# A change to a kernel

A Trainium2 kernel in raw Bass. Each change is traced through the code before it is run; then its result is given, and at the end why.

## The inputs

From the reference program:

~~~python
kernel_name = 'mk_flamingo_gated_d2_seqx_r4_84d505'
~~~

The reference program's inputs, by name, type and shape:

~~~text
x: float32 [2, 512, 1024]
ctx_4096: float32 [2, 1024, 1024]
g_xattn: float32 [2]
g_ffn: float32 [2]
L0_xattn_x1_scale: float32 [1]
L0_xattn_x1_zp: float32 [1]
L0_xattn_x2_scale: float32 [1]
L0_xattn_x2_zp: float32 [1]
L0_ffn_W_base: float32 [1024, 1024]
L0_ffn_b_base: float32 [1024]
L0_ffn_enc0: float32 [32, 1024]
L0_ffn_enc1: float32 [8, 1024]
L0_ffn_coefs0: float32 [3, 1024, 32]
L0_ffn_coefs1: float32 [3, 1024, 8]
L0_ffn_mask0: bool [3, 1024, 32]
L0_ffn_mask1: bool [3, 1024, 8]
L1_xattn_Wq: float32 [1536, 1024]
L1_xattn_Wk: float32 [384, 1024]
L1_xattn_Wv: float32 [384, 1024]
L1_xattn_Wo: float32 [1024, 1536]
L1_ffn_router_weight: float32 [64, 1024]
L1_ffn_router_bias: float32 [64]
L1_ffn_expert_bias: float32 [64, 1024]
~~~

## The kernel

This version passes the check below. Parts that the changes do not touch are left out, as marked.

~~~python
from contextlib import ExitStack
import concourse.bass as bass
from concourse import mybir
from concourse.alu_op_type import AluOpType as ALU
ACT = mybir.ActivationFunctionType
F32 = mybir.dt.float32
F16 = mybir.dt.float16
U8 = mybir.dt.uint8
I32 = mybir.dt.int32
AX = mybir.AxisListType.X
P = 128
D = 1024
NC = D // P
B, QL, CTX = 2, 512, 1024
NT = B * QL // P
TPB = QL // P
SL = CTX + QL
NS = SL // P
KV, G, HD = 4, 4, 96
KVD = KV * HD
QG = G * HD
# ... lines 22 to 27 stand in the diff
MID = 128.0
QMAX = 255.0
WS = 64.0
SCALE = 1.0 / float(HD) ** 0.5
RING = 4
LAG = 3
NSB = SL // 512
# ... lines 35 to 37 left out
PT = 4
HSLAB = 2 * NC * P
HI, LO = 0, 1
def flamingo(nc, x_d, ctx_d, ctx_t_d, par_d, ident_d, wk_d, wv_d, wq_d, wo_d, wb_d, bb_d, ft_d,
             coef_d, mask_d, enc_d, rw_d, rb_d, eb_d, out_d):
    with ExitStack() as ctx:
        def sb(name, shape, dt):
            return ctx.enter_context(nc.sbuf_tensor(name, shape, dt))
        def sem(name):
            return ctx.enter_context(nc.semaphore(name))
        x_res = sb("x_res", [P, NT * D], F32)
        ln_t = sb("ln_t", [P, NT * HSLAB], F16)
        stage = sb("stage", [P, RING, D], F32)
        region_w = sb("region_w", [P, 4 * NC * KVD], F16)
        region_o = sb("region_o", [P, 6176], F16)
# ... lines 53 to 57 left out
        p32 = sb("p32", [P, 2, SL], F32)
        def view(region, start, n, dt=F16):
            per = 2 if (dt == F32 and region.dtype == F16) else 1
            v = region[:, start:start + n * per]
            return v.bitcast(F32) if per == 2 else v
        wk = view(region_w, 0, 2 * NC * KVD).rearrange("p (h c n) -> p h c n", h=2, c=NC)
        wv = view(region_w, 2 * NC * KVD, 2 * NC * KVD).rearrange("p (h c n) -> p h c n", h=2, c=NC)
        wq = wk
# ... lines 66 to 73 stand in the diff
        q_head = view(region_c, 0, 8192).rearrange("p (b g h s) -> p b g h s", b=2, g=G, h=2)
        pt_hi = view(region_c, 8192, PT * SL).rearrange("p (r n q) -> p r n q", r=PT, n=NS)
        o_tok = view(region_c, 8192 + PT * SL, 2 * QG, F32).rearrange("p (r n) -> p r n", r=2)
        pt_lo = view(region_o, 0, PT * SL).rearrange("p (r n q) -> p r n q", r=PT, n=NS)
        p_hi = region_b[:, 0:SL].bitcast(F16).rearrange("p (r s) -> p r s", r=2)
        q2 = region_q[:, :]
# ... lines 80 to 88 left out
        q1_buf = region_s[:, :].rearrange("p (b d) -> p b d", b=2)
        bc_buf = region_b[:, :].rearrange("p (b d) -> p b d", b=2)
        w_land = view(region_q, 0, 2 * NC * KVD, F32).rearrange("p (w c n) -> p w c n", w=2, c=NC)
        coef = view(region_q, 4 * NC * KVD, NC * R * E, F32).rearrange("p (n e) -> p n e", e=E)
        mask_words = region_q[:, 15000:15000 + NC * R * E // 2].bitcast(I32)
        mask = region_q[:, 15000:15000 + NC * R * E // 2].bitcast(U8).rearrange("p (n e) -> p n e", e=E)
# ... lines 95 to 102 left out
        ident = sb("ident", [P, P], F32)
        ident_h = sb("ident_h", [P, P], F16)
        ones_h = sb("ones_h", [P, P], F16)
        par = sb("par", [P, 8], F32)
        tg = sb("tg", [P, 4], F32)
        sc = sb("sc", [P, 16], F32)
        w_sum = sb("w_sum", [P, NC, R], F32)
# ... lines 110 to 137 left out
        ps = ctx.enter_context(nc.psum_tensor("ps", [P, 8, 512], F32))
        S1, Z1, S2, Z2 = 4, 5, 6, 7
        RS1, RS2, ALPHA, CC, CR, CK, TGW, D1, D2, TMP = range(10)
        k_dram = nc.dram_tensor("k_scratch", (B, 2, KVD, SL), F16).ap()
        v_dram = nc.dram_tensor("v_scratch", (B, KV, P, NS, VW), F16).ap()
        par_ld, x_ld, id_ld, small_ld, enc_ld, bb_ld, rb_ld = (
            sem(n) for n in ("par_ld", "x_ld", "id_ld", "small_ld", "enc_ld", "bb_ld", "rb_ld"))
# ... lines 145 to 151 stand in the diff
        k_ready, k_hi_ok, k_lo_ok = sem("k_ready"), sem("k_hi_ok"), sem("k_lo_ok")
        v_ready, v_hi_ok, v_lo_ok = sem("v_ready"), sem("v_hi_ok"), sem("v_lo_ok")
        kv_stored = sem("kv_stored")
        bn_step, bn_go, ln_var, ln_pow, ln_ok = sem("bn_step"), sem("bn_go"), sem("ln_var"), sem("ln_pow"), sem("ln_ok")
# ... lines 156 to 163 stand in the diff
        y2_ok, y3_ok = sem("y2_ok"), sem("y3_ok")
        cast_hi, cast_lo = sem("cast_hi"), sem("cast_lo")
        turned = [sem(f"turned{r}") for r in range(4)]
        ff_ready, ff_ok = sem("ff_ready"), sem("ff_ok")
        k_ld = [sem(f"k_ld{b}") for b in range(B)]
        v_ld = [sem(f"v_ld{b}") for b in range(B)]
        q_ld = [sem(f"q_ld{b}") for b in range(B)]
# ... lines 171 to 188 left out
        def cols(t, start, n):
            return t[:, bass.ds(start, n)]
        def x_tile(i, start=0, n=D):
            return cols(x_res, i * D + start, n)
        def slab(i, h):
            return cols(ln_t, i * HSLAB + h * NC * P, NC * P)
# ... lines 195 to 197 left out
        def bank(i, n=512, m=P):
            return ps[0:m, i, 0:n]
        def wide(i, dt=F32):
            if dt == F16:
                return ps[:, i, :].bitcast(F16)
            return ps[:, i:i + 2, :].rearrange("p b n -> p (b n)")
        def split_passes(a, b):
            return ((a(HI), b(HI)), (a(HI), b(LO)), (a(LO), b(HI)))
# ... lines 206 to 209 left out
        LN1, LN2, LN3, LN4 = 0, NT, 2 * NT, 3 * NT
# ... lines 211 to 248 left out
        def use(m, r):
            return 16 * (m // r + 1)
        block = ctx.enter_context(nc.Block())
        @block.sync
        def _(sp):
            def ring(s, dst, src, used=None, count=0):
                if used is not None:
                    sp.wait_ge(used, count)
                sp.dma_start(dst, src).then_inc(ld[s], 16)
            def pair(s, n):
                return stage[:, s, 0:2 * n].rearrange("p (c n) -> p c n", c=2)
            def load_ctx_t(t, used=None, count=0, pieces=range(RING)):
                b, half = t // 2, t % 2
                src = ctx_t_d[b].rearrange("(c p) s -> p c s", p=P)
                for s in pieces:
                    ring(s, pair(s, QL), src[:, 2 * s:2 * s + 2, half * QL:(half + 1) * QL], used, count + s)
            def load_ctx(b, part):
                for n in range(part * RING, (part + 1) * RING):
                    used, count = (n_done, NC * b + n - RING + 1) if part else (c_split, RING * (2 * b + 1) + n + 1)
                    ring(n % RING, stage[:, n % RING, :], ctx_d[b, n * P:(n + 1) * P, :], used, count)
            def load_x(b):
                for k in range(TPB):
                    i = TPB * b + k
                    sp.dma_start(x_tile(i), x_d[i * P:(i + 1) * P, :]).then_inc(x_ld, 16)
            def store_kv(t, b, s0):
                sp.wait_ge(k_lo_ok, NJ * (t + 1))
                for h in (HI, LO):
                    dst = k_dram[b, h].rearrange("(j p) s -> p j s", p=P)[:, :, s0:s0 + QL]
                    sp.dma_start(dst, k_out[:, :, h, :]).then_inc(kv_stored, 16)
                sp.wait_ge(v_lo_ok, 4 * (t + 1))
                dst = v_dram[b].rearrange("k p s w -> p k s w")[:, :, s0 // P:s0 // P + 4, :]
                sp.dma_start(dst, v_out[:, :, :, :]).then_inc(kv_stored, 16)
            def store_k(b):
                sp.wait_ge(k_lo_ok, NJ * (5 + b))
# ... lines 283 to 295 stand in the diff
            load_x(0)
            load_ctx_t(1, c_split, 1)
# ... lines 298 to 321 stand in the diff
            sp.wait_ge(xc_ok, NT)
            sp.dma_start(bias_rows, bb_d).then_inc(bb_ld, 16)
            def load_wq(g, s):
                sp.wait_ge(w_split, wo_n(g - 1) + s + 1 if g else 0)
                ring(s, pair(s, QG), wq_d[g * P:(g + 1) * P, 2 * s:2 * s + 2, :])
            def load_wo(g, s):
                sp.wait_ge(w_split, wq_n(g) + s + 1 if g else W_E + s + 1)
# ... lines 329 to 437 left out
            sp.wait_ge(out_st, 16 * NT)
        @block.tensor
        def _(pe):
            def passes(out, pairs, first, last):
                for n, (a, b) in enumerate(pairs):
                    ins = nc.tensor.matmul(out, a, b, start=first and n == 0, stop=last and n == len(pairs) - 1)
# ... lines 444 to 525 stand in the diff
                for half in range(2):
                    for c in range(NC):
                        ins = nc.tensor.matmul(bank(2 * (i % 2) + half), cols(ln_t, i * HSLAB + c * P, P),
                                               cols(q2, (i // TPB * NC + c) * D + half * 512, 512),
                                               start=c == 0, stop=c == NC - 1)
                    ins.then_inc(xa_ready, 1)
            def ffn_half(i, half):
# ... lines 533 to 536 left out
                for c in range(NC):
                    ins = passes(bank(4 + half),
# ... lines 539 to 760 left out
        def _(act):
            def copy(out, in_):
                return nc.scalar.activation(out, in_, ACT.Copy)
            def affine(out, in_, scale, bias):
                return nc.scalar.activation(out, in_, ACT.Identity, scale=scale, bias=bias)
            def keys(t):
                if t > 0:
                    act.wait_ge(kv_stored, 48 * t)
                for j in range(NJ):
                    act.wait_ge(k_ready, NJ * t + j + 1)
                    copy(k_out[:, j, HI, :], bank(j)).then_inc(k_hi_ok, 1)
            def values(t, tt):
                act.wait_ge(v_ready, 4 * t + tt + 1)
                copy(v_out[:, :, tt, 0:HD], bank(3 + tt % 2, KVD).rearrange("p (k d) -> p k d", k=KV)
                     ).then_inc(v_hi_ok, 1)
# ... lines 776 to 780 left out
            def split_kv_weights(w, s):
                act.wait_ge(w_ld[w][s], 16)
                cs = slice(2 * s, 2 * s + 2)
                copy((wk, wv)[w][:, HI, cs, :], w_land[:, w, cs, :]).then_inc(w_hi, 1)
            def split_ctx(t, pieces=range(RING)):
                if t >= 2:
                    act.wait_ge(v_ready, 4 * (t - 1))
                for s in pieces:
                    act.wait_ge(ld[s], 16 * (CY_B + 4 * (t // 2) + t % 2 + 1))
                    copy(ctx_t[:, t % 2, 2 * s:2 * s + 2, HI, :],
                         stage[:, s, :].rearrange("p (c n) -> p c n", c=2)).then_inc(c_hi, 1)
            def scale_ctx(b, n):
                s = n % RING
                act.wait_ge(ld[s], 16 * (CY_B + 4 * b + 2 + n // RING + 1))
                affine(stage[:, s, :], stage[:, s, :], sc[:, RS2:RS2 + 1], par[:, Z2:Z2 + 1]).then_inc(n_aff, 1)
            def scale_x(i):
                if i >= 2:
                    act.wait_ge(q1_ok, i - 1)
                y = y_buf[:, i % 2, :]
                normalise(y, i, LN1).then_inc(y1_ok, 1)
                act.wait_ge(y1_ok, i + 1)
                affine(y, y, sc[:, RS1:RS1 + 1], par[:, Z1:Z1 + 1]).then_inc(t1_ok, 1)
# ... lines 803 to 862 stand in the diff
            act.wait_ge(bb_ld, 16)
            nc.scalar.activation(bias_rows, bias_rows, ACT.Copy, scale=tg[:, 2:3]).then_inc(bias_ok, 1)
            def take_high(n, y):
                if n >= 4:
                    act.wait_ge(turned[n % 4], landed(n - 4))
                copy(cast[:, n % 4, HI, :], y).then_inc(cast_hi, 1)
            def norm2(i, last):
# ... lines 870 to 872 left out
                normalise(y, i, LN2).then_inc(y2_ok, 1)
# ... lines 874 to 1017 left out
        def _(dve):
            def minus(out, a, b):
                return nc.vector.tensor_tensor(out, a, b, ALU.subtract)
            def stats(i, ln):
                n = ln + i
                dve.sem_inc(bn_go, 1)
                for half in range(2):
                    ins = nc.vector.bn_stats(bn[:, half, :], x_tile(i, half * 512, 512))
# ... lines 1026 to 1031 left out
                nc.vector.tensor_scalar(cols(var_c, n, 1), mv[:, 1:2], EPS, None, ALU.add).then_inc(ln_var, 1)
            def keys(t):
                for j in range(NJ):
                    dve.wait_ge(k_hi_ok, NJ * t + j + 1)
                    minus(k_out[:, j, LO, :], bank(j), k_out[:, j, HI, :]).then_inc(k_lo_ok, 1)
            def values(t, tt):
                dve.wait_ge(v_hi_ok, 4 * t + tt + 1)
                minus(v_out[:, :, tt, HD:VW], bank(3 + tt % 2, KVD).rearrange("p (k d) -> p k d", k=KV),
                      v_out[:, :, tt, 0:HD]).then_inc(v_lo_ok, 1)
            def col(i):
                return sc[:, i:i + 1]
            def scalar(i, out, in_, s1, s2, op0, op1=ALU.bypass):
# ... lines 1044 to 1065 stand in the diff
                nc.vector.tensor_scalar(stage[:, s, :], stage[:, s, :], 0.0, QMAX, ALU.max, ALU.min
                                        ).then_inc(n_clip, 1)
                dve.wait_ge(n_clip, NC * b + n + 1)
                nc.vector.tensor_scalar(cols(q2, (NC * b + n) * D, D), stage[:, s, :], MAGIC, MAGIC + MID,
                                        ALU.add, ALU.subtract).then_inc(n_done, 1)
            def quant_x(i):
                y, q = y_buf[:, i % 2, :], q1_buf[:, i % 2, :]
                dve.wait_ge(t1_ok, i + 1)
# ... lines 1074 to 1126 stand in the diff
                for half in range(2):
                    part = stage[:, s, half * 512:(half + 1) * 512]
                    dve.wait_ge(dl_ready, 2 * c + half + 1)
                    nc.vector.scalar_tensor_tensor(part, part, WS, bank((4, 6)[c % 2] + half), ALU.mult, ALU.add
                                                   ).then_inc(we_sum, 1)
            def add_cross(i):
                dve.wait_ge(xc_ok, i + 1)
                for half in range(2):
                    xh = x_tile(i, half * 512, 512)
# ... lines 1136 to 1141 stand in the diff
                dve.wait_ge(cast_hi, n + 1)
                minus(cast[:, n % 4, LO, :], y, cast[:, n % 4, HI, :]).then_inc(cast_lo, 1)
            def take_low2(i):
                take_low(N_Y2[i], y_buf[:, i % 2, :])
            def take_low3(i):
                take_low(N_Y3[i], y3_buf)
            for i in range(NT // 2):
# ... lines 1149 to 1161 stand in the diff
                xh = x_tile(i, half * 512, 512)
                dve.wait_ge(ff_ready, 2 * i + half + 1)
                nc.vector.scalar_tensor_tensor(xh, bank(4 + half), col(TGW), xh, ALU.mult, ALU.add
# ... lines 1165 to 1350 left out
        def _(pool):
            def tt(out, a, b, op):
                return nc.gpsimd.tensor_tensor(out, a, b, op)
            def deviations(i, ln):
                n = ln + i
                pool.wait_ge(ln_var, n + 1)
# ... lines 1357 to 1387 stand in the diff
                pool.wait_ge(y2_ok, i + 1)
                tt(x_tile(i), x_tile(i), bias_rows, ALU.add).then_inc(xbias_ok, 1)
                deviations(i, LN3)
            def take_low_o(k):
                pool.wait_ge(o_hi_ok, k + 1)
                tt(o_cast[:, LO, :], o_tok[:, k % 2, :], o_cast[:, HI, :], ALU.subtract).then_inc(o_lo_ok, 1)
# ... lines 1394 to 1401 left out
            def split_wo(n, s):
                pool.wait_ge(w_hi, n + 1)
                cs = slice(s * 256, (s + 1) * 256)
# ... lines 1405 to 1446 left out
def kernel(x, ctx_4096, g_xattn, g_ffn, L0_xattn_x1_scale, L0_xattn_x1_zp, L0_xattn_x2_scale, L0_xattn_x2_zp,
# ... lines 1448 to 1454 left out
    def by_chunk(w):
        return c(w.reshape(NC, P, -1).transpose(1, 0, 2))
    def rows(v):
        return c(np.broadcast_to(v.reshape(1, -1), (P, v.size)))
    o = np.arange(D)
    table = np.zeros((D, D))
    table[0] = 1 / np.sqrt(D)
    for k in range(1, D // 2):
# ... lines 1463 to 1469 stand in the diff
    wq = L1_xattn_Wq.T.reshape(NC, P, KV, QG).transpose(2, 1, 0, 3).reshape(KV * P, NC, QG)
    wo = L1_xattn_Wo.T.reshape(KV, NJ, P, D).transpose(0, 2, 1, 3).reshape(KV * P, NJ, D)
    host = {
        "x": c(x.reshape(B * QL, D)),
# ... lines 1474 to 1478 left out
        "wk": by_chunk(L1_xattn_Wk.T),
        "wv": by_chunk(L1_xattn_Wv.T),
        "wq": c(wq),
# ... lines 1482 to 1488 stand in the diff
        "rw": by_chunk(L1_ffn_router_weight.T),
        "rb": rows(L1_ffn_router_bias),
# ... lines 1491 to 1493 left out
    aps = [nc.dram_tensor(f"{name}_in", a.shape, I32 if name == "mask" else F32, kind="ExternalInput").ap()
           for name, a in host.items()]
# ... lines 1496 to 1499 left out
~~~

## The check

Each version is built for the chip and then run in the instruction-level simulator with its race detector on. The run must end, and the outputs must be finite and agree with the reference within bounds. A version can fail by a data race, a semaphore race, a deadlock, NaN or inf, wrong values, a read of memory that it has not written, or a refusal by the build. The simulator fills memory that was never written with NaN and refuses most reads of bytes that still belong to an earlier tile.

## Change 1, to the kernel above

~~~diff
--- before.py
+++ after.py
@@ -22,6 +22,7 @@
 NJ = QG // P
 VW = 2 * HD
 E, R = 3, 40
+R2, RK = 64, 104
 NE, TOP = 64, 8
 EPS = 1e-5
 MAGIC = 1.5 * 2.0 ** 23
@@ -66,8 +67,11 @@
         wo = view(region_w, 2 * NC * KVD, 2 * NJ * D).rearrange("p (h j n) -> p h j n", h=2, j=NJ)
         k_out = view(region_o, 0, NJ * 2 * QL).rearrange("p (j h s) -> p j h s", j=NJ, h=2)
         v_out = view(region_o, NJ * 2 * QL, KV * 4 * VW).rearrange("p (k t w) -> p k t w", k=KV, t=4)
-        enc_f = view(region_o, 0, D, F32)
-        enc = view(region_o, 2 * D, 2 * D).rearrange("p (h d) -> p h d", h=2)
+        low = p32[:, :, :].rearrange("p r s -> p (r s)")
+        enc_f = low[:, 0:D]
+        enc = low[:, D:2 * D].bitcast(F16).rearrange("p (h d) -> p h d", h=2)
+        csum = low[:, 2 * D:2 * D + D // 2].bitcast(F16)
+        w_hl = low[:, 5 * D // 2:5 * D // 2 + NC * RK // 2].bitcast(F16).rearrange("p (c m) -> p c m", c=NC)
         u_t = view(region_o, 4 * D, 2 * D).rearrange("p (h o) -> p h o", h=2)
         ctx_t = view(region_c, 0, 16384).rearrange("p (b c h s) -> p b c h s", b=2, c=NC, h=2)
         w_eff = view(region_c, 0, 16384).rearrange("p (h c n) -> p h c n", h=2, c=NC)
@@ -145,7 +149,7 @@
         ld = [sem(f"ld{s}") for s in range(RING)]
         w_ld = [[sem(f"{w}_ld{s}") for s in range(RING)] for w in ("wk", "wv")]
         const_ok, half_ok, tanh_ok, scal_step, scal_ok = (sem(n) for n in ("const_ok", "half_ok", "tanh_ok", "scal_step", "scal_ok"))
-        wsum_step, wsum_ok = sem("wsum_step"), sem("wsum_ok")
+        wsum_step, wsum_hi, wsum_ok = sem("wsum_step"), sem("wsum_hi"), sem("wsum_ok")
         w_hi, w_split = sem("w_hi"), sem("w_split")
         c_hi, c_split = sem("c_hi"), sem("c_split")
         n_aff, n_clip, n_done = sem("n_aff"), sem("n_clip"), sem("n_done")
@@ -156,8 +160,12 @@
         y1_ok, t1_ok, q1_clip, q1_ok, rowq_ok, beta_ok = (
             sem(n) for n in ("y1_ok", "t1_ok", "q1_clip", "q1_ok", "rowq_ok", "beta_ok"))
         xb_ok, xc_ok = sem("xb_ok"), sem("xc_ok")
-        tq_ready, tq_ok, cs_ready, cs_ok = (sem(n) for n in ("tq_ready", "tq_ok", "cs_ready", "cs_ok"))
-        f_used, u_hi, u_lo, enc_hi, enc_ok = (sem(n) for n in ("f_used", "u_hi", "u_lo", "enc_hi", "enc_ok"))
+        tx_ld = [sem(f"tx_ld{r}") for r in range(2)]
+        csum_step, csum_ok, cs_ready, cs_ok = (sem(n) for n in ("csum_step", "csum_ok", "cs_ready", "cs_ok"))
+        f_used, u_zero, u_hi, u_lo, low_zero, enc_hi, enc_ok = (
+            sem(n) for n in ("f_used", "u_zero", "u_hi", "u_lo", "low_zero", "enc_hi", "enc_ok"))
+        c0_ld, w0_ld, c0_hi, w0_hi, c0_lo, w0_lo = (
+            sem(n) for n in ("c0_ld", "w0_ld", "c0_hi", "w0_hi", "c0_lo", "w0_lo"))
         dl_ready, we_sum, we_hi, we_ok = (sem(n) for n in ("dl_ready", "we_sum", "we_hi", "we_ok"))
         bias_ok, xbias_ok = sem("bias_ok"), sem("xbias_ok")
         xa_ready, xa_ok = sem("xa_ready"), sem("xa_ok")
@@ -283,13 +291,24 @@
                 for h in (HI, LO):
                     dst = k_dram[b, h].rearrange("(j p) s -> p j s", p=P)[:, :, CTX:SL]
                     sp.dma_start(dst, k_out[:, :, h, :]).then_inc(k4_st, 16)
-            sp.dma_start(par[:, :], par_d).then_inc(par_ld, 16)
             def load_w(w, w_d, s):
                 cs = slice(2 * s, 2 * s + 2)
                 sp.dma_start(w_land[:, w, cs, :], w_d[:, cs, :]).then_inc(w_ld[w][s], 16)
-            for s in range(RING):
+            def turn_x(i):
+                sp.wait_ge(q1_ok, i + 1)
+                sp.dma_start_transpose(slab(i, HI).rearrange("p (c k) -> p c k", c=NC), q1_buf[:, i % 2, :]
+                                       ).then_inc(tx_ld[i % 2], 16)
+            def load_ft(n, used, count):
+                ring(n % RING, stage[:, n % RING, :], ft_d[:, n, :], used, count)
+            chunks = ctx_t_d[0].rearrange("(c p) s -> p c s", p=P)
+            sp.dma_start(stage[:, 0, 0:QL], chunks[:, 0, 0:QL]).then_inc(c0_ld, 16)
+            sp.dma_start(w_land[:, 0, 0, :], wk_d[:, 0, :]).then_inc(w0_ld, 16)
+            sp.dma_start(par[:, :], par_d).then_inc(par_ld, 16)
+            sp.dma_start(stage[:, 0, QL:2 * QL], chunks[:, 1, 0:QL]).then_inc(ld[0], 16)
+            sp.dma_start(w_land[:, 0, 1, :], wk_d[:, 1, :]).then_inc(w_ld[0][0], 16)
+            for s in range(1, RING):
+                load_ctx_t(0, pieces=(s,))
                 load_w(0, wk_d, s)
-                load_ctx_t(0, pieces=(s,))
             for s in range(RING):
                 load_w(1, wv_d, s)
             sp.dma_start(ident[:, :], ident_d).then_inc(id_ld, 16)
@@ -298,24 +317,32 @@
             sp.dma_start(coef, coef_d).then_inc(small_ld, 16)
             sp.dma_start(mask_words, mask_d).then_inc(small_ld, 16)
             sp.dma_start(rb[:, :], rb_d).then_inc(rb_ld, 16)
-            sp.wait_ge(x_ld, 16 * TPB)
+            load_ctx(0, 0)
+            turn_x(0)
+            turn_x(1)
+            load_ctx(0, 1)
+            store_kv(0, 0, 0)
             load_x(1)
-            load_ctx(0, 0)
-            store_kv(0, 0, 0)
-            load_ctx(0, 1)
+            sp.wait_ge(low_zero, 2)
+            sp.dma_start(enc_f[0:R, :], enc_d).then_inc(enc_ld, 16)
+            sp.dma_start(enc_f[R2:RK, :], enc_d).then_inc(enc_ld, 16)
+            turn_x(2)
             load_ctx_t(2, n_done, RING + 1)
+            turn_x(3)
+            load_ctx_t(3, c_split, 2 * RING + 1)
             store_kv(1, 0, QL)
-            load_ctx_t(3, c_split, 2 * RING + 1)
+            turn_x(4)
+            turn_x(5)
             load_ctx(1, 0)
+            load_ctx(1, 1)
             store_kv(2, 1, 0)
-            load_ctx(1, 1)
-            for n in range(NC):
-                if n == RING:
-                    store_kv(3, 1, QL)
-                    sp.wait_ge(kv_stored, 4 * 48)
-                    sp.dma_start(enc_f[0:R, :], enc_d).then_inc(enc_ld, 16)
-                used, count = (n_done, NC + RING + n + 1) if n < RING else (f_used, n - RING + 1)
-                ring(n % RING, stage[:, n % RING, :], ft_d[:, n, :], used, count)
+            turn_x(6)
+            for n in range(RING):
+                load_ft(n, n_done, NC + RING + n + 1)
+            turn_x(7)
+            store_kv(3, 1, QL)
+            for n in range(RING, NC):
+                load_ft(n, f_used, n - RING + 1)
             for n in range(NC):
                 used, count = (f_used, RING + n + 1) if n < RING else (we_ok, n - RING + 1)
                 ring(n % RING, stage[:, n % RING, :], wb_d[n * P:(n + 1) * P, :], used, count)
@@ -444,82 +471,97 @@
                 return ins
             def by_tile(out):
                 return out.rearrange("p (t k) -> p t k", t=TPB)
-            def project_k(t, chunk_wait, x_of, shape=lambda out: out, waits=True):
-                if waits:
+            def project_k(t, chunk_wait, x_of, shape=lambda out: out, chunks=range(NC)):
+                if t > 0:
                     pe.wait_ge(k_lo_ok, NJ * t)
-                for c in range(NC):
+                for c in chunks:
                     chunk_wait(c)
                     for j in range(NJ):
                         ins = passes(shape(bank(j)), split_passes(lambda h: wk[:, h, c, j * P:(j + 1) * P],
                                                                   lambda h: x_of(c, h)), c == 0, c == NC - 1)
                         if c == NC - 1:
                             ins.then_inc(k_ready, 1)
-            def project_v(t, tt, tile_of, between=lambda c: None, waits=True):
-                if waits or tt > 1:
+            def first_keys():
+                for n, (hw, hx) in enumerate(((HI, HI), (LO, HI), (HI, LO))):
+                    if n == 0:
+                        pe.wait_ge(c0_hi, 1)
+                        pe.wait_ge(w0_hi, 1)
+                    elif n == 1:
+                        pe.wait_ge(w0_lo, 1)
+                    else:
+                        pe.wait_ge(c0_lo, 1)
+                    for j in range(NJ):
+                        nc.tensor.matmul(bank(j), wk[:, hw, 0, j * P:(j + 1) * P], ctx_t[:, 0, 0, hx, :],
+                                         start=n == 0, stop=False)
+            def project_v(t, tt, tile_of, chunk_wait=lambda c: None):
+                if t > 0 or tt > 1:
                     pe.wait_ge(v_lo_ok, 4 * t + max(0, tt - 1))
                 for c in range(NC):
+                    chunk_wait(c)
                     ins = passes(bank(3 + tt % 2, KVD), split_passes(lambda h: tile_of(c, h), lambda h: wv[:, h, c, :]),
                                  c == 0, c == NC - 1)
-                    if c == NC - 1:
-                        ins.then_inc(v_ready, 1)
-                    between(c)
-            def transpose_q1(i, k):
-                pe.wait_ge(const_ok, 2)
-                pe.wait_ge(q1_ok, i + 1)
-                for c in range(NC):
-                    ins = nc.tensor.transpose(wide((5, 7)[k % 2], F16)[:, c * P:(c + 1) * P],
-                                              q1_buf[:, k % 2, c * P:(c + 1) * P], ident_h[:, :])
-                ins.then_inc(tq_ready, 1)
-            with pe.Fori(0, B) as b:
+                ins.then_inc(v_ready, 1)
+            def column_sums(b):
+                pe.wait_ge(csum_ok, b + 1)
+                if b > 0:
+                    pe.wait_ge(cs_ok, 2 * b)
                 for half in range(2):
-                    t = 2 * b + half
-                    def chunk(c):
-                        if c % 2 == 0:
-                            pe.wait_ge(w_split, c // 2 + 1)
-                            pe.wait_ge(c_split, RING * t + c // 2 + 1)
-                    project_k(t, chunk, lambda c, h: ctx_t[:, half, c, h, :], waits=half > 0)
-                    pe.wait_ge(w_split, 2 * RING)
-                    for tt in range(TPB):
-                        project_v(t, tt, lambda c, h: ctx_t[:, half, c, h, tt * P:(tt + 1) * P], waits=half > 0)
-                    for k in (2 * half, 2 * half + 1):
-                        if half > 0:
-                            pe.wait_ge(tq_ok, TPB * b + 2)
-                        transpose_q1(TPB * b + k, k)
-                pe.wait_ge(n_done, NC * (b + 1))
-                for half in range(2):
-                    if half == 1:
-                        pe.wait_ge(tq_ok, TPB * (b + 1))
-                    for c in range(NC):
-                        ins = nc.tensor.matmul(bank(6 + half), ones_h[:, :],
-                                               cols(q2, b * NC * D + c * D + half * 512, 512),
-                                               start=c == 0, stop=c == NC - 1)
-                    ins.then_inc(cs_ready, 1)
-                pe.wait_ge(v_lo_ok, 2 * TPB * (b + 1))
+                    nc.tensor.matmul(bank(6 + half), ones_h[:, :], csum[:, half * 512:(half + 1) * 512],
+                                     start=True, stop=True).then_inc(cs_ready, 1)
+            def keys_landed(t):
+                def wait(c):
+                    if c % 2 == 0 or c == 1 and t == 0:
+                        pe.wait_ge(w_split, c // 2 + 1)
+                        pe.wait_ge(c_split, RING * t + c // 2 + 1)
+                return wait
+            def values_landed(c):
+                if c % 2 == 0:
+                    pe.wait_ge(w_split, RING + c // 2 + 1)
+            for t in range(4):
+                half = t % 2
+                if t == 0:
+                    first_keys()
+                project_k(t, keys_landed(t), lambda c, h: ctx_t[:, half, c, h, :], chunks=range(1 if t == 0 else 0, NC))
+                if t == 2:
+                    pe.wait_ge(const_ok, 2)
+                    column_sums(0)
+                for tt in range(TPB):
+                    project_v(t, tt, lambda c, h: ctx_t[:, half, c, h, tt * P:(tt + 1) * P],
+                              values_landed if t == 0 and tt == 0 else lambda c: None)
+            column_sums(1)
             pe.wait_ge(wsum_ok, 1)
             pe.wait_ge(k_lo_ok, 4 * NJ)
-            pe.wait_ge(v_lo_ok, 4 * 4)
+            pe.wait_ge(v_lo_ok, 4 * 4 - 1)
             for c in range(NC):
                 pe.wait_ge(ld[c % RING], 16 * (CY_F + c // RING + 1))
+                table = stage[:, c % RING, :].bitcast(F16).rearrange("p (h n) -> p h n", h=2)
                 for half in range(2):
-                    ins = nc.tensor.matmul(bank(2 + half, 512, R), w_sum[:, c, :],
-                                           stage[:, c % RING, half * 512:(half + 1) * 512],
-                                           start=c == 0, stop=c == NC - 1)
+                    hs = slice(half * 512, (half + 1) * 512)
+                    nc.tensor.matmul(bank(2 + half, 512, RK), w_hl[:, c, :], table[:, HI, hs],
+                                     start=c == 0, stop=False, skip_group_check=True)
+                    ins = nc.tensor.matmul(bank(2 + half, 512, R), w_hl[:, c, 0:R], table[:, LO, hs],
+                                           start=False, stop=c == NC - 1, skip_group_check=True)
                 ins.then_inc(f_used, 1)
             def low_rank(c):
                 if c == 0:
                     pe.wait_ge(enc_ok, 1)
+                    pe.wait_ge(u_hi, 2)
                     pe.wait_ge(u_lo, 2)
+                    pe.wait_ge(v_lo_ok, 4 * 4)
+                if c == 1:
                     pe.wait_ge(cs_ok, 2 * B)
-                    pe.wait_ge(tq_ok, NT)
                 if c >= 2:
                     pe.wait_ge(we_sum, 2 * (c - 1))
                 for half in range(2):
-                    ins = passes(bank((4, 6)[c % 2] + half),
-                                 split_passes(lambda h: enc[0:R, h, c * P:(c + 1) * P],
-                                              lambda h: u_t[0:R, h, half * 512:(half + 1) * 512]), True, True)
-                    ins.then_inc(dl_ready, 1)
+                    out = bank((4, 6)[c % 2] + half)
+                    hs = slice(half * 512, (half + 1) * 512)
+                    nc.tensor.matmul(out, enc[0:RK, 0, c * P:(c + 1) * P], u_t[0:RK, 0, hs], start=True, stop=False)
+                    nc.tensor.matmul(out, enc[0:RK, 1, c * P:(c + 1) * P], u_t[0:RK, 1, hs], start=False, stop=True
+                                     ).then_inc(dl_ready, 1)
             def cross(i):
+                pe.wait_ge(tx_ld[i % 2], use(i, 2))
                 if i == 1:
+                    pe.wait_ge(u_hi, 2)
                     pe.wait_ge(u_lo, 2)
                 if i >= 2:
                     pe.wait_ge(xa_ok, 2 * (i - 1))
@@ -803,60 +845,91 @@
             def add_beta(i):
                 act.wait_ge(beta_ok, i + 1)
                 nc.scalar.activation(x_tile(i), x_tile(i), ACT.Identity, bias=cols(beta, i, 1)).then_inc(xb_ok, 1)
-            def take_q1(i):
-                act.wait_ge(tq_ready, i + 1)
-                copy(slab(i, HI), wide((5, 7)[i % 2], F16)).then_inc(tq_ok, 1)
-            for s in range(RING):
-                split_kv_weights(0, s)
-                split_ctx(0, (s,))
-            for s in range(RING):
-                split_kv_weights(1, s)
-            act.wait_ge(scal_ok, 1)
-            act.wait_ge(id_ld, 16)
-            copy(ident_h[:, :], ident[:, :]).then_inc(const_ok, 1)
-            for b in range(B):
-                t, i0 = 2 * b, TPB * b
-                if b > 0:
-                    scale_x(i0)
-                    scale_x(i0 + 1)
-                keys(t)
-                values(t, 0)
-                if b == 0:
-                    scale_x(i0)
-                    scale_x(i0 + 1)
-                values(t, 1)
-                split_ctx(t + 1, (0, 1))
-                values(t, 2)
-                split_ctx(t + 1, (2, 3))
-                values(t, 3)
-                take_q1(i0)
-                take_q1(i0 + 1)
-                for n in range(4):
-                    scale_ctx(b, n)
-                scale_x(i0 + 2)
-                scale_x(i0 + 3)
-                keys(t + 1)
-                for tt in range(TPB):
-                    values(t + 1, tt)
-                    if tt < 2:
-                        scale_ctx(b, 4 + 2 * tt)
-                        scale_ctx(b, 5 + 2 * tt)
-                    add_beta(i0 + tt)
-                if b + 1 < B:
-                    split_ctx(t + 2, (0,))
-                take_q1(i0 + 2)
-                take_q1(i0 + 3)
-                if b + 1 < B:
-                    split_ctx(t + 2, range(1, RING))
+            def column_rows(b):
                 for half in range(2):
                     act.wait_ge(cs_ready, 2 * b + half + 1)
                     nc.scalar.activation(cols(region_b, b * D + half * 512, 512), bank(6 + half), ACT.Copy,
                                          scale=sc[:, CC:CC + 1]).then_inc(cs_ok, 1)
-            act.wait_ge(enc_ld, 16)
-            copy(enc[0:R, HI, :], enc_f[0:R, :]).then_inc(enc_hi, 1)
+            act.wait_ge(c0_ld, 16)
+            copy(ctx_t[:, 0, 0, HI, :], stage[:, 0, 0:QL]).then_inc(c0_hi, 1)
+            act.wait_ge(w0_ld, 16)
+            copy(wk[:, HI, 0, :], w_land[:, 0, 0, :]).then_inc(w0_hi, 1)
+            act.wait_ge(ld[0], 16)
+            copy(ctx_t[:, 0, 1, HI, :], stage[:, 0, QL:2 * QL]).then_inc(c_hi, 1)
+            act.wait_ge(w_ld[0][0], 16)
+            copy(wk[:, HI, 1, :], w_land[:, 0, 1, :]).then_inc(w_hi, 1)
+            for s in range(1, RING):
+                split_ctx(0, (s,))
+                split_kv_weights(0, s)
+            for s in range(RING):
+                split_kv_weights(1, s)
+            act.wait_ge(id_ld, 16)
+            copy(ident_h[:, :], ident[:, :]).then_inc(const_ok, 1)
+            split_ctx(1, (0, 1, 2))
+            keys(0)
+            split_ctx(1, (3,))
+            values(0, 0)
+            act.wait_ge(scal_ok, 1)
+            scale_x(0)
+            values(0, 1)
+            scale_x(1)
+            values(0, 2)
+            scale_ctx(0, 0)
+            scale_ctx(0, 1)
+            values(0, 3)
+            scale_ctx(0, 2)
+            scale_ctx(0, 3)
+            scale_x(2)
+            for n in range(RING, NC):
+                scale_ctx(0, n)
+            keys(1)
+            scale_x(3)
+            values(1, 0)
+            split_ctx(2, (0, 1))
+            add_beta(0)
+            add_beta(1)
+            values(1, 1)
+            split_ctx(2, (2, 3))
+            add_beta(2)
+            values(1, 2)
+            add_beta(3)
+            values(1, 3)
+            split_ctx(3)
+            scale_x(4)
+            scale_x(5)
+            act.wait_ge(wsum_step, 2)
+            copy(w_hl[:, :, 0:R], w_sum[:, :, :]).then_inc(wsum_hi, 1)
+            keys(2)
+            column_rows(0)
+            values(2, 0)
+            scale_ctx(1, 0)
+            scale_ctx(1, 1)
+            values(2, 1)
+            scale_ctx(1, 2)
+            scale_ctx(1, 3)
+            values(2, 2)
+            scale_x(6)
+            values(2, 3)
+            for n in range(RING, NC):
+                scale_ctx(1, n)
+            act.wait_ge(enc_ld, 32)
+            copy(enc[0:RK, 1, :], enc_f[0:RK, :]).then_inc(enc_hi, 1)
+            copy(enc[0:R2, 0, :], enc_f[0:R2, :]).then_inc(enc_hi, 1)
+            keys(3)
+            scale_x(7)
+            values(3, 0)
+            add_beta(4)
+            add_beta(5)
+            values(3, 1)
+            add_beta(6)
+            values(3, 2)
+            add_beta(7)
+            values(3, 3)
+            column_rows(1)
             act.wait_ge(f_used, NC)
-            for half in range(2):
-                copy(u_t[0:R, HI, half * 512:(half + 1) * 512], bank(2 + half, 512, R)).then_inc(u_hi, 1)
+            act.wait_ge(u_zero, 1)
+            copy(u_t[0:R, 0, :], ps[0:R, 2:4, :].rearrange("p b n -> p (b n)")).then_inc(u_hi, 1)
+            copy(u_t[R2:RK, 0, :], ps[0:R, 2:4, :].rearrange("p b n -> p (b n)")).then_inc(u_hi, 1)
             for c in range(NC):
                 act.wait_ge(we_sum, 2 * (c + 1))
                 copy(w_eff[:, HI, c, :], stage[:, c % RING, :]).then_inc(we_hi, 1)
@@ -1044,22 +1117,10 @@
                 nc.vector.tensor_scalar(col(out), in_, s1, s2, op0, op1).then_inc(scal_step, 1)
                 dve.wait_ge(scal_step, i + 1)
             nc.vector.memset(ones_h[:, :], 1.0).then_inc(const_ok, 1)
-            dve.wait_ge(par_ld, 16)
-            dve.wait_ge(tanh_ok, 1)
-            nc.vector.reciprocal(col(RS1), par[:, S1:S1 + 1])
-            nc.vector.reciprocal(col(RS2), par[:, S2:S2 + 1])
-            scalar(0, ALPHA, tg[:, 0:1], par[:, S1:S1 + 1], par[:, S2:S2 + 1], ALU.mult, ALU.mult)
-            scalar(1, D1, par[:, Z1:Z1 + 1], -1.0, MID, ALU.mult, ALU.add)
-            scalar(2, D2, par[:, Z2:Z2 + 1], -1.0, MID, ALU.mult, ALU.add)
-            scalar(3, CC, col(D1), col(ALPHA), None, ALU.mult)
-            scalar(4, CR, col(D2), col(ALPHA), None, ALU.mult)
-            scalar(5, CK, col(CR), col(D1), float(D), ALU.mult, ALU.mult)
-            nc.vector.tensor_scalar(col(TGW), tg[:, 2:3], 1.0 / WS, None, ALU.mult).then_inc(scal_ok, 1)
-            def split_kv_weights(w):
-                for s in range(RING):
-                    cs, k = slice(2 * s, 2 * s + 2), (wk, wv)[w]
-                    dve.wait_ge(w_hi, RING * w + s + 1)
-                    minus(k[:, LO, cs, :], w_land[:, w, cs, :], k[:, HI, cs, :]).then_inc(w_split, 1)
+            def split_kv_weights(w, s):
+                cs, k = slice(2 * s, 2 * s + 2), (wk, wv)[w]
+                dve.wait_ge(w_hi, RING * w + s + 1)
+                minus(k[:, LO, cs, :], w_land[:, w, cs, :], k[:, HI, cs, :]).then_inc(w_split, 1)
             def quant_ctx(b, n):
                 s = n % RING
                 dve.wait_ge(n_aff, NC * b + n + 1)
@@ -1074,53 +1135,96 @@
                 nc.vector.tensor_scalar(y, y, 0.0, QMAX, ALU.max, ALU.min).then_inc(q1_clip, 1)
                 dve.wait_ge(q1_clip, i + 1)
                 if i >= 2:
-                    dve.wait_ge(tq_ready, i - 1)
+                    dve.wait_ge(tx_ld[i % 2], use(i - 2, 2))
                 nc.vector.tensor_scalar(q, y, MAGIC, MAGIC + MID, ALU.add, ALU.subtract).then_inc(q1_ok, 1)
                 dve.wait_ge(q1_ok, i + 1)
                 nc.vector.reduce_sum(cols(row_q, i, 1), q, axis=AX).then_inc(rowq_ok, 1)
                 dve.wait_ge(rowq_ok, i + 1)
                 nc.vector.tensor_scalar(cols(beta, i, 1), cols(row_q, i, 1), col(CR), col(CK), ALU.mult, ALU.add
                                         ).then_inc(beta_ok, 1)
-            for w in range(2):
-                split_kv_weights(w)
+            dve.wait_ge(w0_hi, 1)
+            minus(wk[:, LO, 0, :], w_land[:, 0, 0, :], wk[:, HI, 0, :]).then_inc(w0_lo, 1)
+            dve.wait_ge(w_hi, 1)
+            minus(wk[:, LO, 1, :], w_land[:, 0, 1, :], wk[:, HI, 1, :]).then_inc(w_split, 1)
+            for s in range(1, RING):
+                split_kv_weights(0, s)
+            dve.wait_ge(par_ld, 16)
+            dve.wait_ge(tanh_ok, 1)
+            nc.vector.reciprocal(col(RS1), par[:, S1:S1 + 1])
+            nc.vector.reciprocal(col(RS2), par[:, S2:S2 + 1])
+            scalar(0, ALPHA, tg[:, 0:1], par[:, S1:S1 + 1], par[:, S2:S2 + 1], ALU.mult, ALU.mult)
+            scalar(1, D1, par[:, Z1:Z1 + 1], -1.0, MID, ALU.mult, ALU.add)
+            scalar(2, D2, par[:, Z2:Z2 + 1], -1.0, MID, ALU.mult, ALU.add)
+            scalar(3, CC, col(D1), col(ALPHA), None, ALU.mult)
+            scalar(4, CR, col(D2), col(ALPHA), None, ALU.mult)
+            scalar(5, CK, col(CR), col(D1), float(D), ALU.mult, ALU.mult)
+            nc.vector.tensor_scalar(col(TGW), tg[:, 2:3], 1.0 / WS, None, ALU.mult).then_inc(scal_ok, 1)
             dve.wait_ge(scal_ok, 1)
-            for b in range(B):
-                t, i0 = 2 * b, TPB * b
-                dve.wait_ge(x_ld, 16 * TPB * (b + 1))
-                for k in range(TPB):
-                    stats(i0 + k, LN1)
-                if b > 0:
-                    quant_x(i0)
-                    quant_x(i0 + 1)
-                keys(t)
-                values(t, 0)
-                if b == 0:
-                    quant_x(i0)
-                    quant_x(i0 + 1)
-                for tt in range(1, TPB):
-                    values(t, tt)
-                if b == 0:
-                    dve.wait_ge(small_ld, 32)
-                    nc.vector.tensor_tensor(coef, coef, mask, ALU.mult).then_inc(wsum_step, 1)
-                    dve.wait_ge(wsum_step, 1)
-                    nc.vector.reduce_sum(w_sum[:, :, :].rearrange("p c r -> p (c r)"), coef, axis=AX
-                                         ).then_inc(wsum_ok, 1)
-                for n in range(4):
-                    quant_ctx(b, n)
-                quant_x(i0 + 2)
-                quant_x(i0 + 3)
-                keys(t + 1)
-                for tt in range(TPB):
-                    values(t + 1, tt)
-                    if tt < 2:
-                        quant_ctx(b, 4 + 2 * tt)
-                        quant_ctx(b, 5 + 2 * tt)
+            for s in range(RING):
+                split_kv_weights(1, s)
+            dve.wait_ge(x_ld, 16 * TPB)
+            stats(0, LN1)
+            keys(0)
+            stats(1, LN1)
+            values(0, 0)
+            stats(2, LN1)
+            stats(3, LN1)
+            values(0, 1)
+            quant_x(0)
+            quant_x(1)
+            values(0, 2)
+            quant_ctx(0, 0)
+            quant_ctx(0, 1)
+            values(0, 3)
+            quant_ctx(0, 2)
+            quant_ctx(0, 3)
+            quant_x(2)
+            for n in range(RING, NC):
+                quant_ctx(0, n)
+            keys(1)
+            dve.wait_ge(x_ld, 2 * 16 * TPB)
+            stats(4, LN1)
+            quant_x(3)
+            values(1, 0)
+            stats(5, LN1)
+            values(1, 1)
+            stats(6, LN1)
+            stats(7, LN1)
+            values(1, 2)
+            dve.wait_ge(small_ld, 32)
+            nc.vector.tensor_tensor(coef, coef, mask, ALU.mult).then_inc(wsum_step, 1)
+            dve.wait_ge(wsum_step, 1)
+            nc.vector.reduce_sum(w_sum[:, :, :].rearrange("p c r -> p (c r)"), coef, axis=AX).then_inc(wsum_step, 1)
+            values(1, 3)
+            quant_x(4)
+            quant_x(5)
+            dve.wait_ge(wsum_hi, 1)
+            minus(w_hl[:, :, R2:RK], w_sum[:, :, :], w_hl[:, :, 0:R]).then_inc(wsum_ok, 1)
+            keys(2)
+            values(2, 0)
+            quant_ctx(1, 0)
+            quant_ctx(1, 1)
+            values(2, 1)
+            quant_ctx(1, 2)
+            quant_ctx(1, 3)
+            values(2, 2)
+            quant_x(6)
+            values(2, 3)
+            for n in range(RING, NC):
+                quant_ctx(1, n)
             dve.wait_ge(enc_hi, 1)
-            minus(enc[0:R, LO, :], enc_f[0:R, :], enc[0:R, HI, :]).then_inc(enc_ok, 1)
-            for half in range(2):
-                hs = slice(half * 512, (half + 1) * 512)
-                dve.wait_ge(u_hi, half + 1)
-                minus(u_t[0:R, LO, hs], bank(2 + half, 512, R), u_t[0:R, HI, hs]).then_inc(u_lo, 1)
+            minus(enc[R2:RK, 0, :], enc_f[R2:RK, :], enc[R2:RK, 1, :]).then_inc(enc_ok, 1)
+            keys(3)
+            quant_x(7)
+            for tt in range(TPB):
+                values(3, tt)
+            dve.wait_ge(kv_stored, 4 * 48)
+            nc.vector.memset(u_t[R2 // 2:R2, :, :], 0.0).then_inc(u_zero, 1)
+            dve.wait_ge(u_zero, 1)
+            dve.wait_ge(f_used, NC)
+            nc.vector.tensor_copy(u_t[R2:RK, 1, :], ps[R2:RK, 2:4, :].rearrange("p b n -> p (b n)")).then_inc(u_lo, 1)
+            dve.wait_ge(u_hi, 1)
+            minus(u_t[0:R, 1, :], ps[0:R, 2:4, :].rearrange("p b n -> p (b n)"), u_t[0:R, 0, :]).then_inc(u_lo, 1)
             def add_low_rank(c):
                 s = c % RING
                 dve.wait_ge(ld[s], 16 * (CY_WB + c // RING + 1))
@@ -1136,6 +1240,7 @@
                     dve.wait_ge(xa_ready, 2 * i + half + 1)
                     nc.vector.scalar_tensor_tensor(xh, bank(2 * (i % 2) + half), col(ALPHA), xh, ALU.mult, ALU.add
                                                    ).then_inc(xa_ok, 1)
+            def cross_stats(i):
                 dve.wait_ge(xa_ok, 2 * i + 2)
                 stats(i, LN2)
             def take_low(n, y):
@@ -1149,13 +1254,20 @@
                 add_cross(i)
                 add_low_rank(2 * i)
                 add_low_rank(2 * i + 1)
+                if i > 0:
+                    cross_stats(i - 1)
             add_cross(4)
+            cross_stats(3)
             add_cross(5)
             take_low2(0)
+            cross_stats(4)
             add_cross(6)
+            cross_stats(5)
             take_low2(1)
             add_cross(7)
+            cross_stats(6)
             take_low2(2)
+            cross_stats(7)
             def add_ffn(i, half):
                 if half == 0:
                     dve.wait_ge(xbias_ok, i + 1)
@@ -1357,31 +1469,61 @@
                 tt(cols(rstd, n, 1), cols(var_c, n, 1), mhalf[:, :], ALU.pow).then_inc(ln_pow, 1)
                 pool.wait_ge(ln_pow, n + 1)
                 tt(cols(nmr, n, 1), cols(nmean, n, 1), cols(rstd, n, 1), ALU.mult).then_inc(ln_ok, 1)
-            def split_ctx(t, half):
-                for s in range(RING):
+            def split_ctx(t, pieces):
+                for s in pieces:
                     pool.wait_ge(c_hi, RING * t + s + 1)
-                    tt(ctx_t[:, half, 2 * s:2 * s + 2, LO, :], stage[:, s, :].rearrange("p (c n) -> p c n", c=2),
-                       ctx_t[:, half, 2 * s:2 * s + 2, HI, :], ALU.subtract).then_inc(c_split, 1)
+                    tt(ctx_t[:, t % 2, 2 * s:2 * s + 2, LO, :], stage[:, s, :].rearrange("p (c n) -> p c n", c=2),
+                       ctx_t[:, t % 2, 2 * s:2 * s + 2, HI, :], ALU.subtract).then_inc(c_split, 1)
+            def sum_chunks(b, chunks):
+                for n in chunks:
+                    rows = cols(q2, (NC * b + n) * D, D)
+                    pool.wait_ge(n_done, NC * b + n + 1)
+                    if n == 1:
+                        if b > 0:
+                            pool.wait_ge(cs_ready, 2 * b)
+                        ins = tt(csum, cols(q2, NC * b * D, D), rows, ALU.add)
+                    else:
+                        pool.wait_ge(csum_step, (NC - 2) * b + n - 1)
+                        ins = tt(csum, csum, rows, ALU.add)
+                    ins.then_inc(csum_ok if n == NC - 1 else csum_step, 1)
             def add_columns(b):
                 pool.wait_ge(cs_ok, 2 * b + 2)
                 for k in range(TPB):
                     i = TPB * b + k
                     pool.wait_ge(xb_ok, i + 1)
                     tt(x_tile(i), x_tile(i), bc_buf[:, b, :], ALU.add).then_inc(xc_ok, 1)
+            nc.gpsimd.memset(enc_f, 0.0).then_inc(low_zero, 1)
+            nc.gpsimd.memset(w_hl[:, :, R:R2], 0.0).then_inc(low_zero, 1)
             nc.gpsimd.memset(mhalf[:, :], -0.5).then_inc(half_ok, 1)
             pool.wait_ge(half_ok, 1)
-            for b in range(B):
-                split_ctx(2 * b, 0)
-                for k in range(TPB):
-                    deviations(TPB * b + k, LN1)
-                split_ctx(2 * b + 1, 1)
-                if b > 0:
-                    add_columns(b - 1)
-            add_columns(B - 1)
+            pool.wait_ge(c0_hi, 1)
+            tt(ctx_t[:, 0, 0, LO, :], stage[:, 0, 0:QL], ctx_t[:, 0, 0, HI, :], ALU.subtract).then_inc(c0_lo, 1)
+            pool.wait_ge(c_hi, 1)
+            tt(ctx_t[:, 0, 1, LO, :], stage[:, 0, QL:2 * QL], ctx_t[:, 0, 1, HI, :], ALU.subtract).then_inc(c_split, 1)
+            split_ctx(0, (1, 2, 3))
+            split_ctx(1, (0, 1, 2))
+            deviations(0, LN1)
+            split_ctx(1, (3,))
+            for i in range(1, TPB):
+                deviations(i, LN1)
+            sum_chunks(0, (1, 2, 3))
+            split_ctx(2, (0, 1))
+            deviations(4, LN1)
+            sum_chunks(0, (4, 5))
+            split_ctx(2, (2, 3))
+            for i in range(TPB + 1, NT):
+                deviations(i, LN1)
+            sum_chunks(0, (6, 7))
+            split_ctx(3, range(RING))
+            add_columns(0)
+            sum_chunks(1, range(1, NC))
+            add_columns(1)
             for c in range(NC):
                 pool.wait_ge(we_hi, c + 1)
                 tt(w_eff[:, LO, c, :], stage[:, c % RING, :], w_eff[:, HI, c, :], ALU.subtract).then_inc(we_ok, 1)
-            with pool.Fori(0, NT) as i:
+                if c >= 5:
+                    deviations(c - 5, LN2)
+            for i in range(3, NT):
                 deviations(i, LN2)
             pool.wait_ge(bias_ok, 1)
             with pool.Fori(0, NT) as i:
@@ -1463,7 +1605,10 @@
         table[2 * k - 1] = np.sqrt(2 / D) * np.cos(2 * np.pi * (k * o % D) / D)
         table[2 * k] = np.sqrt(2 / D) * np.sin(2 * np.pi * (k * o % D) / D)
     table[D - 1] = (1 - 2 * (o % 2)) / np.sqrt(D)
-    table = (table * (WS / 2)).astype(np.float32)
+    table = table * (WS / 2)
+    halves = np.zeros((D, 2, D), np.float16)
+    halves[:, HI] = table
+    halves[:, LO] = table - halves[:, HI]
     coef = np.concatenate([L0_ffn_coefs0, L0_ffn_coefs1], 2).transpose(1, 2, 0)
     mask = np.concatenate([L0_ffn_mask0, L0_ffn_mask1], 2).transpose(1, 2, 0)
     eb = np.concatenate([L1_ffn_expert_bias, L1_ffn_expert_bias], 0)
@@ -1482,7 +1627,7 @@
         "wo": c(wo),
         "wb": c(L0_ffn_W_base.T),
         "bb": rows(L0_ffn_b_base),
-        "ft": by_chunk(table),
+        "ft": by_chunk(halves.reshape(D, 2 * D)).view(np.float32),
         "coef": by_chunk(coef.reshape(D, R * E)).reshape(P, NC * R, E),
         "mask": by_chunk(mask.reshape(D, R * E)).view(np.int32),
         "enc": c(np.concatenate([L0_ffn_enc0, L0_ffn_enc1], 0)),
~~~

### Trace

1. Hunks in order.
 - Constants: R2=64, RK=104.
 - Views: `enc_f`, `enc`, `csum`, `w_hl` move into `p32`. `u_t` stays in `region_o`.
 - Semaphores: `tx_ld`, `csum_*`, `u_zero`, `low_zero`, `c0_*`, `w0_*`, `wsum_hi` are added. `tq_*` go.
 - SP: first chunk is split, `turn_x` DMA transposes are added, loads and stores are reordered, and `enc_d` is loaded twice.
 - PE: `first_keys`, unrolled projections, column sums from `csum`, table matmuls of 104 and 40 rows in banks 2 and 3, and two-matmul `low_rank`.
 - ACT and DVE: unrolled order, stacked `enc` and `u_t`, delayed `cross_stats`.
 - Pool: zeroing, chunk sums, early LN2 deviations.
 - Host: fp16 halves of the table.

2. Space in `p32`: 2*1536 = 3072 fp32. `enc_f` takes 0–1024, `enc` 1024–2048, `csum` 2048–2560 and `w_hl` 2560–2976. These fit without overlap. `k_out` spans 0–3072 fp16 of `region_o`, `v_out` 3072–6144, and `u_t` 4096–6144, so `u_t` overlaps `v_out`. DVE waits `kv_stored, 4 * 48` before zeroing, and ACT waits `u_zero, 1`, which closes that overlap. Other aliases of `p32` could lie in the left-out lines and are not guessed at.

3. First chunk. ACT writes `ctx_t[:,0,0,HI]` (`c0_hi`) and `wk[:,HI,0]` (`w0_hi`). DVE writes the low weight (`w0_lo`) and Pool the low context (`c0_lo`). `first_keys` waits for each before the pass that reads it. Start is only at n=0 in banks 0, 1 and 2; chunk 1 continues with start false. Chunk 1 waits `w_split` 1 and `c_split` 1; chunk 2 waits 2 and 2. The totals still reach 4 for each tensor.

4. Stage ring. Each slot receives t0, t1, ctx b0 in two parts, t2, t3, then ctx b1 in two parts. ACT expects cycles 1, 2, 3, 4, 5, 6, 7, 8 above `CY_B`, as before. Slot 0's first cycle has one `ld[0]` increment because the other half uses `c0_ld`. Reloads wait c_split 1+s, c_split 5+n, n_done 1 to 4, n_done 5+s, c_split 9+s, c_split 13+n, n_done 9 to 12 and n_done 13+n. Each names the last reader of the slot. Did dropping `sp.wait_ge(x_ld, 16 * TPB)` let `load_x(1)` mix with the first four increments? `store_kv(0, 0, 0)` precedes it and waits `v_lo_ok` 4, which DVE reaches only after its `x_ld` 64 wait. Closed.

5. Transposes. `turn_x(i)` waits q1_ok i+1. `quant_x(i)` waits for tx_ld[i%2] of i-2 before rewriting the buffer, so i=2 waits 16, i=4 waits 32 and i=7 waits 48. Thus two transfers never share an unordered count. `cross(i)` waits `use(i, 2)`, 16 for i=0 and 64 for i=7. The operand is two-byte, 128 partitions, SBUF destination, on SP. All of these are one stream, so the Trainium skill's DMA page warning about two streams does not arise among them.

6. Deadlock by hand.
 - Start: ACT runs `split_ctx(1, (0, 1, 2))`, `keys(0)`, the fourth piece, then `values(0, 0)` and `scale_x(0)`. DVE has stats 0 before keys, and Pool takes deviation 0 after three pieces.
 - Middle: ACT `keys(1)` needs `kv_stored` 48. SP reaches that store after `load_ctx(0, 1)`, needing n_done 4, which DVE gives earlier. DVE's x_ld 128 wait follows `keys(1)`, while SP issues `load_x(1)` after store 0. `quant_x(4)` needs turn 2 and `quant_x(5)` needs turn 3; SP issues both before `store_kv(1, 0, QL)`.
 - `wsum_hi` follows ACT `scale_x(5)`, whose deviation 5 needs DVE stats 5, already issued.
 - Late: `column_rows(0)` follows ACT keys(2); PE does `column_sums(0)` after those keys; Pool's sum 0 needs no later ACT event. `keys(3)` needs store 2, then `scale_x(7)` feeds `quant_x(7)`, whose buffer needs turn 5. `store_kv(3, 1, QL)` precedes the `f_used` loads. No cycle appears.

7. Column sums. `csum_step` reaches 6 in block 0, chunk 7 waits 6, and block 1 chunk 2 waits 6+1=7, which chunk 1 supplies. Rewriting waits cs_ready 2. The eight centred integers stay within 1024, exact in fp16. Does removing PE's n_done wait leave `cross` reading unfinished `q2`? `csum_ok` 2 comes after Pool waited for n_done 16. Closed.

8. Table. Pool zeros w_hl columns 40–63, ACT fills 0–39, DVE fills 64–103. PE has waited `csum_ok` from later Pool work, so the zeros are ordered. The c=0 matmul with start covers 104 rows; the 40-row matmul adds without start. Rows 0–39 give A=W_hi*T and rows 64–103 give B=W_lo*T_hi. Banks 2 and 3 are free by k_lo_ok 12 and v_lo_ok 15; bank 4 waits for 16 in `low_rank`.

9. Low rank. Slot 0 pairs enc_hi with A_hi and enc_lo with A_hi. Slot 1 pairs enc_hi with A_lo and with B. That restores the product. Rows 40–63 of `enc` come from zeroed `enc_f`, ordered by `low_zero` 2 and `enc_ld` 32. Rows 32–63 of `u_t` are zero before 32–39 are filled. Is `enc[0:R2, 0]` ready, given that `enc_ok` follows only enc_hi 1? PE also waits u_hi 2 from later instructions on ACT, a strict FIFO by the skill's TensorE page. Closed.

10. PSUM readers. DVE's copy of rows 64–103 beside ACT's read of rows 0–39 is in different quadrants. DVE then waits only `u_hi, 1` and reads `ps[0:R, 2:4]`, while ACT's second copy reads the same rows and banks. Nothing orders these two reads. The Trainium skill's PSUM page counts read against read on one bank and quadrant as a collision on the chip. No bytes are written, so it is not a data race in the ordinary sense; whether the simulator's detector reports paired reads is not shown. This is the one open exposure.

11. LN2. DVE finishes stats 0 after low rank 3, stats 1 after 5 and stats 2 after 7. Pool asks for them after splits 5, 6 and 7. Weight reload 7 needs only we_ok 4, so the early deviations hold nothing up. `take_low2(0)` needs only deviation 0. The remaining stats precede their consumers.

12. Counts, values and orders close. The riskiest new access is the paired PSUM read in step 10. Both reads see stable data because `cross(1)` waits `u_hi` 2 and `u_lo` 2 before rewriting banks 2 and 3, but those waits do not separate the readers. The forecast is a pass, with a bank conflict report as the main alternative.

Verdict before the run: it passes the check (chance of passing: 64 in 100).

### Result

The version failed with a data race.

~~~text
PsumBankConflict: PSUM bank conflict (core 0): DVE READ(ps) and the earlier Activation READ(ps) both use PSUM bank 2, partitions 0-31, and nothing orders them: the earlier instruction is Activation instruction #105 and engine DVE is only synchronized with Activation instructions through #104.
Prior Instruction I-9812 : ACT Activation out=[dt.float16@region_o_set+399360:[[6176, 40], [1, 1024]]] in=[dt.float32@ps_set+1024:[[4096, 40], [1, 1024]], 0, 1, 0] func=ActivationFunctionType.Copy  update:S[u_hi]++1
Current Instruction I-11267 : DVE TensorTensor wait:S[u_hi]>=1 out=[dt.float16@region_o_set+5120:[[6176, 40], [1, 1024]]] in=[dt.float32@ps_set+1024:[[4096, 40], [1, 1024]], dt.float16@region_o_set+4096:[[6176, 40], [1, 1024]]] op=AluOpType.subtract  update:S[u_lo]++1
~~~

## Trying a fix

Step 10 of the trace found it: I-9812 is ACT's second `u_t` copy, instruction #105. I-11267 is DVE's `minus`, whose `u_hi` wait of 1 covers only #104. Both read partitions 0-31 of bank 2. The wait must count both copies.

~~~diff
--- before.py
+++ after.py
@@ -1224,5 +1224,5 @@
             dve.wait_ge(f_used, NC)
             nc.vector.tensor_copy(u_t[R2:RK, 1, :], ps[R2:RK, 2:4, :].rearrange("p b n -> p (b n)")).then_inc(u_lo, 1)
-            dve.wait_ge(u_hi, 1)
+            dve.wait_ge(u_hi, 2)
             minus(u_t[0:R, 1, :], ps[0:R, 2:4, :].rearrange("p b n -> p (b n)"), u_t[0:R, 0, :]).then_inc(u_lo, 1)
             def add_low_rank(c):
~~~

With the count at 2, both ACT reads of banks 2 and 3 end before DVE's `minus` begins. DVE's earlier `tensor_copy` reads partitions 64-103, in other quadrants. Neither ACT copy waits for anything after `u_zero`, which DVE has already given, so no cycle arises. The remaining risk is a later fault that this stop hid, in the early LN2 statistics, the reuse of `p32` in left-out lines, or the numerical bounds. Chance of passing: 79 in 100.

The patched version passed the check.

The run confirms that with a count of 2 the check reports no fault, though the patched version was not run on a chip. The patch cures the fault: the subtraction now follows both ACT reads. It gives up only the overlap of that subtraction with ACT's second copy, which was the collision itself. All of change 1 stays, and the pass bears out none of the risks that the forecast listed.

## Why change 1 failed

The Trainium skill's PSUM page gives the rule: two engines may not access one bank and 32-partition quadrant at once, reads included. The value 1 was enough for the data, but not for the bank.

Before the change, ACT read each bank once, and DVE waited `u_hi, half + 1` before reading bank `2 + half`. ACT's next read was then of the other bank.

On a chip, by the same page, overlapping reads raise `PSUM_COLLISION` and mostly return wrong data.

The trace in hindsight. The forecast was wrong, though step 10 reached the exact pair: "DVE then waits only `u_hi, 1`" and "Nothing orders these two reads." It left open whether paired reads are reported, noting that "No bytes are written". The PSUM page, which step 10 itself cites, counts reads against reads as a collision. That rule, with a wait of 1 against two increments, showed the fault before the run. Step 12 named the missing order again and still forecast a pass.

Step 10's other remark holds: rows 64-103 and rows 0-39 lie in different quadrants.

Step 4 also holds for slot 0: its first reload waits `c_split, 1`, which comes from Pool's subtraction of chunk 1, the last reader, and Pool's subtraction of chunk 0 stands before it on the same queue.

To carry over. When a change adds a second reader of a PSUM region on one engine under a shared semaphore, recount the wait of every other engine that touches the same bank and quadrant, reads included: unless something else already keeps the accesses apart in time, the count must cover the last access that could overlap, even where the data needs only the first.
